# A change to a kernel

A Trainium2 kernel in raw Bass. Each change is traced through the code before it is run; then its result is given, and at the end why.

## The inputs

From the reference program:

~~~python
kernel_name = 'mk_flamingo_gated_d2_seqx_r4_47b527'
~~~

The reference program's inputs, by name, type and shape:

~~~text
x: float32 [16, 128, 512]
ctx_2048: float32 [16, 128, 512]
mask_BxS2_bk0: bool [16, 128]
g_xattn: float32 [2]
g_ffn: float32 [2]
L0_xattn_norm_w: float32 [512]
L0_xattn_wq: float32 [512, 512]
L0_xattn_wk: float32 [512, 512]
L0_xattn_wv: float32 [512, 512]
L0_xattn_wo: float32 [512, 512]
L0_xattn_wg: float32 [512, 512]
L0_ffn_weight: float32 [512, 512]
L0_ffn_bias: float32 [512]
L1_ffn_gate_w: float32 [16, 512]
L1_ffn_expert_bias: float32 [16]
L1_ffn_w1: float32 [16, 512, 352]
L1_ffn_w2: float32 [16, 352, 512]
L1_ffn_w3: float32 [16, 512, 352]
L1_ffn_sw1: float32 [512, 704]
L1_ffn_sw2: float32 [704, 512]
L1_ffn_sw3: float32 [512, 704]
~~~

## The kernel

This version passes the check below. Parts that the changes do not touch are left out, as marked.

~~~python
from contextlib import ExitStack
import concourse.bass as bass
from concourse import mybir
ALU = mybir.AluOpType
ACT = mybir.ActivationFunctionType
AX = mybir.AxisListType
F32 = mybir.dt.float32
F32R = mybir.dt.float32r
BF16 = mybir.dt.bfloat16
U8 = mybir.dt.uint8
U32 = mybir.dt.uint32
I32 = mybir.dt.int32
P = 128
NB, S, D = 16, 128, 512
KC = D // P
GB = 4
NG = NB // GB
GT = GB * S
NH, HD = 16, 32
HQ = P // HD
# ... lines 21 to 24 left out
E, I, TOPK = 16, 352, 4
EG, TOPG = 4, 2
T_ALL = NB * S
NT = T_ALL * TOPK // P + E
PADS = P
NSH = 2
UT = 4
# ... lines 32 to 37 stand in the diff
META = AT_TRIPS + 1
EARLY, XT_PAD, ROWS_PAD = 2, 2560, 432
def mm3(pe, out, lhs, rhs, first, last):
    pe.matmul(out, lhs(0), rhs(0), start=first, stop=False)
    pe.matmul(out, lhs(0), rhs(1), start=False, stop=False)
    return pe.matmul(out, lhs(1), rhs(0), start=False, stop=last)
def program(nc, x, ctx_in, mask, g_x, g_f, norm_w, wq, wk, wv, wo, wg, fw, fb,
            gate_w, ebias, w1, w2, w3, sw1, sw2, sw3, out):
    with ExitStack() as top:
        def sb(name, shape, dt=F32):
            return top.enter_context(nc.sbuf_tensor(name, shape, dt))
        X = sb("X", [P, NB, D])
# ... lines 50 to 69 left out
def row_scale(dve, c, done, tiles, eps):
    t, bst, mean = c["tmp16"][:, :, tiles], c["bst"][:, tiles, :], c["mean"][:, tiles]
    diff, squares, var, r1 = (t[:, k, :] for k in range(4))
# ... lines 73 to 92 left out
def attention_and_ternary(nc, c, x, g_x, g_f, fw, fb, ctx_in, mask, norm_w, wq, wk, wv, wo, wg, sw1, sw2, sw3):
    X, identF = c["X"], c["identF"]
    with ExitStack() as st:
        def sb(name, shape, dt=F32):
            return st.enter_context(nc.sbuf_tensor(name, shape, dt))
        def sem(name):
            return st.enter_context(nc.semaphore(name))
        def bank(name, n):
            return [st.enter_context(nc.psum_tensor(f"{name}{i}", [P, 512], F32)) for i in range(n)]
# ... lines 102 to 113 left out
        with ExitStack() as shortly:
            sraw = shortly.enter_context(nc.sbuf_tensor("shared_raw", [P, P + RAW], F32))
# ... lines 116 to 123 left out
        gs = sb("gs", [P, 2, D])
# ... lines 125 to 128 left out
        o = sb("o", [P, D])
        oT = sb("oT", [P, 2, KC, S], F32R)
        upd = sb("upd", [P, D])
        wT = sb("fwT", [P, KC, D], BF16)
        grow = sb("fgrow", [P, D])
        brow = sb("fbrow", [P, D])
        u = sb("fu", [P, D])
        uT = sb("fuT", [P, D], BF16)
# ... lines 137 to 142 left out
        ak, aq = (flat(W["k"][:, :, :, :])[:, n * 4 * D:(n + 1) * 4 * D].rearrange("p (b h d) -> p b h d", b=2, h=2) for n in range(2))
        avT = flat(W["v"][:, :, :, :])[:, 0:4 * D].rearrange("p (b h d) -> p b h d", b=2, h=2)
        as_ = flat(W["q"][:, :, :, :]).rearrange("p (m h d) -> p m h d", m=KC, h=2)
        asg = flat(kT[:, :, :, :]).rearrange("p (m d) -> p m d", m=KC)
# ... lines 147 to 153 stand in the diff
        flat_ = lambda t: t[:, :, :, :].rearrange("p b j m -> p (b j m)")
        raw = dict(k=[X[:, GB + o_, :] for o_ in range(KC)], q=[X[:, 2 * GB + o_, :] for o_ in range(KC)],
                   v=[X[:, 3 * GB + o_, :] for o_ in range(KC)], g=[t[:, 1, :, :].rearrange("p k t -> p (k t)")[:, h * D:(h + 1) * D] for t in (qT, kT) for h in range(2)],
                   o=[flat_(t)[:, h * D:(h + 1) * D] for t in (pr, pT) for h in range(2)])
# ... lines 158 to 161 left out
        NU, NH2 = NB * HQ, 2 * NB
# ... lines 163 to 196 left out
        NQ, FIRST = GB * HQ, 3
# ... lines 198 to 254 left out
        M_KINDS, X_UPD, STATS = BY_ACT + BY_DVE, ("oP", "fm"), ("sx", "st", "sf")
# ... lines 256 to 265 left out
        def wait(eng, sem_, n):
            if n > 0:
                eng.wait_ge(sem_, n)
        w_in = {n: sem(f"w_in_{n}") for n in ORDER}
        g_in, nw_in, mask_in, mg_in, b_in, c_in, f_in = (sem(n) for n in (
            "g_in", "nw_in", "mask_in", "mg_in", "b_in", "c_in", "f_in"))
        x_in = [sem(f"x_in{q}") for q in range(NG)]
        zeroed, consts, gates_bc, tg_ready, hg_ready, b_ready = (sem(n) for n in (
            "zeroed", "consts", "gates_bc", "tg_ready", "hg_ready", "b_ready"))
        m_ready, m_tr, m_col = sem("m_ready"), sem("m_tr"), sem("m_col")
        w_tr, w_hi, w_lo = sem("w_tr"), sem("w_hi"), sem("w_lo")
        seen, scales, powered, x_norm, mrow_ready = (sem(n) for n in ("seen", "scales", "powered", "x_norm", "mrow_ready"))
        t_fill, t_hi, t_lo, m_fill, m_act, m_dve = (sem(n) for n in ("t_fill", "t_hi", "t_lo", "m_fill", "m_act", "m_dve"))
        s_half, s_fill, s_out, p_exp, pv = (sem(n) for n in ("s_half", "s_fill", "s_out", "p_exp", "pv"))
        o_norm, r_out, o_hi, o_lo = (sem(n) for n in ("o_norm", "r_out", "o_hi", "o_lo"))
        added, biased, q_step, f_step, some_ok = (sem(n) for n in ("added", "biased", "q_step", "f_step", "some_ok"))
        ac_in = [sem(f"ac_in{n}") for n in range(GB)]
        a_norm, aq_hi, ak_hi, aq_lo, as_fill, as_hi, as_lo, as_used, a_scales, a_powered, a_seen, a_shift = (sem(n) for n in (
            "a_norm", "aq_hi", "ak_hi", "aq_lo", "as_fill", "as_hi", "as_lo", "as_used", "a_scales", "a_powered", "a_seen", "a_shift"))
        row_ready = sem("row_ready")
# ... lines 286 to 297 left out
        with nc.Block() as block:
            @block.sync
            def _(sp):
# ... lines 301 to 303 left out
                def load_w(n):
                    for o_ in range(KC):
                        sp.dma_start(raw[n][o_], dram[n][o_ * P:(o_ + 1) * P, :]).then_inc(w_in[n], 16)
# ... lines 307 to 327 left out
                sp.dma_start(brow[:, :], fb.rearrange("(a n) -> a n", a=1).to_broadcast([P, D])).then_inc(b_in, 16)
# ... lines 329 to 331 left out
                for s in plan:
# ... lines 333 to 344 left out
                        sp.dma_start(c["rows_d"][s[1] * P:(s[1] + 1) * P, :], rows[:, s[1], :]).then_inc(c["row_out"][s[1]], 16)
                    elif s[0] == "sw":
                        projected(sp, "g", NB - 1)
# ... lines 348 to 357 stand in the diff
                    elif s[0] == "fq" and s[1] + 1 < KC:
                        sp.wait_ge(f_step, F_STEPS * s[1] + 7)
                        load_fw(s[1] + 1)
# ... lines 361 to 364 left out
            def _(pool):
# ... lines 366 to 378 left out
                def power(i, second):
                    t, nh = c["tmp16"][:, :, scaled[i]], c["nhalf"][:, scaled[i]]
                    src, dst = (6, 5) if second else (4, 3)
                    pool.wait_ge(scales, SCALE_STEPS * i + (10 if second else 7))
                    pool.tensor_tensor(t[:, dst, :], t[:, src, :], nh, ALU.pow).then_inc(powered, 1)
# ... lines 384 to 421 left out
            def _(pe):
                def weight(n):
                    pe.wait_ge(w_in[n], 16 * KC)
                    for kc in range(KC):
                        f = KC * ORDER.index(n) + kc
                        wait(pe, w_hi, f - len(RING) + 1)
                        wait(pe, w_lo, f - len(RING) + 1)
# ... lines 429 to 432 left out
                def transposes(s, tf):
                    kind, t, bk = s[0], s[1], T[(tf - 1) % 2]
# ... lines 435 to 444 left out
                def project(s, mf):
                    kind, t, bk = s[0], s[1], M[(mf - 1) % 2]
# ... lines 447 to 456 left out
                    else:
                        w = W["o" if kind == "oP" else kind]
                        cols = slice(t % 2 * S, t % 2 * S + S)
# ... lines 460 to 465 left out
                for s in plan:
# ... lines 467 to 546 left out
                    elif kind in ("Sa", "Sb"):
                        b, half, late = t // 2, t % 2, kind == "Sb"
                        cols = slice(b % 2 * S, b % 2 * S + S)
# ... lines 550 to 594 left out
            def _(act):
                for s in plan:
# ... lines 597 to 610 left out
                    elif kind in T_KINDS:
# ... lines 612 to 625 left out
                        elif kind in SPLIT:
                            wait(act, m_fill, max(at(M_KINDS, (n, b)) for n in "gv" for b in (t // 2 * 2 - 4, t // 2 * 2 - 3)))
                            wait(act, m_fill, max(at(M_KINDS, (n, t // 2 - 2, KC - 1)) for n in "qk"))
                            dst = (xT if kind == "xT" else cT)[:, t // 2 % 2, 0, :, t % 2 * S:(t % 2 + 1) * S]
# ... lines 630 to 706 left out
            def _(dve):
# ... lines 708 to 711 left out
                def scale_a(i):
                    tiles = scaled[i]
                    t, bst = c["tmp16"][:, :, tiles], c["bst"][:, tiles, :]
                    mean, diff, squares, var, r1 = c["mean"][:, tiles], t[:, 0, :], t[:, 1, :], t[:, 2, :], t[:, 3, :]
# ... lines 716 to 723 left out
                def scale_b(i, ms_eps):
                    t = c["tmp16"][:, :, scaled[i]]
                    var, r1, ms = t[:, 2, :], t[:, 3, :], t[:, 6, :]
# ... lines 727 to 780 left out
                for s in plan:
# ... lines 782 to 844 left out
                    elif kind == "ra":
                        last = max(at(STATS, ("sx" if t < FIRST else "st", b)) for b in range(*scaled[t].indices(NB)))
# ... lines 847 to 852 left out
                    elif kind == "nm":
                        wait(dve, t_fill, at(T_KINDS, ("xT", t - 2)))
                        dve.tensor_scalar(xn[:, t % 2, :], X[:, t, :], c["mean"][:, t:t + 1], c["rstd"][:, t:t + 1],
                                          ALU.subtract, ALU.mult).then_inc(x_norm, 1)
# ... lines 857 to 885 left out
                    elif kind == "sm":
                        bk = SC[t % 2][:, :].rearrange("p (j m) -> p j m", j=HQ)
                        dve.wait_ge(s_fill, t + 1)
                        dve.tensor_reduce(mx[:, t % 2, :], bk, AX.X, ALU.max).then_inc(s_out, 1)
# ... lines 890 to 902 left out
                    elif kind == "oT":
                        hi_, lo_ = (oT[:, h, :, :].rearrange("p k t -> p (k t)") for h in range(2))
                        dve.wait_ge(o_hi, t + 1)
                        dve.tensor_tensor(lo_, o[:, :], hi_.bitcast(F32), ALU.subtract).then_inc(o_lo, 1)
def experts(nc, c, gate_w, ebias, w1, w2, w3, sw1, sw2, sw3, out):
    rows_d = c["rows_d"]
    with ExitStack() as st:
        def sb(name, shape, dt=F32):
            return st.enter_context(nc.sbuf_tensor(name, shape, dt))
        m = dict(meta=sb("m_meta", [1, META], I32),
                 pos=sb("m_pos", [P, NB, 8]), vals=sb("m_vals", [P, NB, TOPK, 3]), rows_d=rows_d, out_rows=out.rearrange("b p d -> (b p) d"),
                 stored=st.enter_context(nc.semaphore("stored")),
                 first=sb("m_first", [P, 2, D]), g_in=[st.enter_context(nc.semaphore(f"g_in{b}")) for b in range(UT)],
                 rowid=sb("m_rowid", [P, NT + UT], U32), wgt=sb("m_wgt", [P, NT + 3]),
                 W13=sb("m_W13", [P, 2, KC, 2, I], F32R), W2=sb("m_W2", [P, 2, 3, D], F32R))
        with ExitStack() as shortly:
            m["raw"] = shortly.enter_context(nc.sbuf_tensor("m_raw", [P, 2, RAW], F32))
# ... lines 920 to 925 left out
def raw13(m, place):
    return m["raw"][:, place, 0:2 * KC * I].rearrange("p a (k j i) -> p (a k) j i", k=KC, j=2)
def raw2(m, place):
    return m["raw"][:, place, 2 * KC * I:RAW].rearrange("p a (k d) -> p (a k) d", k=3)
def weights_at(eng, m, n):
    return bass.ds(eng.value_load(m["meta"][0:1, bass.ds(n + AT_PLACE, 1)], min_val=0, max_val=1), 1)
def load_expert(sp, m, w1, w3, e, place, done):
    for j, w in enumerate((w1, w3)):
        sp.dma_start(raw13(m, place)[:, :, j, :], w[bass.ds(e, 1)].rearrange("e (k p) i -> p (e k) i", p=P)).then_inc(done, 16)
def load_expert_out(sp, m, w2, e, place, done):
    sp.dma_start(raw2(m, place)[:, 0:2, :], w2[bass.ds(e, 1), 0:2 * P, :].rearrange("e (k p) i -> p (e k) i", p=P)).then_inc(done, 16)
    sp.dma_start(raw2(m, place)[0:IC[2], 2, :], w2[bass.ds(e, 1), 2 * P:I, :].rearrange("e p i -> p (e i)")).then_inc(done, 16)
# ... lines 938 to 940 left out
def row_place(m, b):
    return m["first"][:, b, :] if b < 2 else m["later"][:, b - 2, :]
def routing_and_shared_expert(nc, c, m, gate_w, ebias, w1, w2, w3, sw1, sw2, sw3):
    X = c["X"]
    with ExitStack() as st:
        def sb(name, shape, dt=F32):
            return st.enter_context(nc.sbuf_tensor(name, shape, dt))
        def sem(name):
            return st.enter_context(nc.semaphore(name))
        def bank(name, n):
# ... lines 951 to 968 stand in the diff
        selB = sb("r_selB", [P, NB, E], BF16)
        J = NT
        iE = sb("r_iE", [P, E])
# ... lines 972 to 976 left out
        spare = m["W13"][:, :, :, :, :].rearrange("p a k j i -> p (a k j i)")
# ... lines 978 to 991 left out
        free = m["W2"].rearrange("p a k d -> p (a k d)")
        spot_at = [free[:, e * P:(e + 1) * P] for e in range(E + 1)]
        spread = free[:, (E + 1) * P:(E + 1) * P + (E + 1) * (E + 1)].rearrange("p (e f) -> p e f", e=E + 1)
        spare_of, spare_t, spare_j = triB[0:E + 1, :], CP[0:E + 1, 0:P], CP[:, P:P + NT]
# ... lines 996 to 1007 stand in the diff
        early = early[:, 6 * NB * E:]
        top8 = early[:, 0:NB * 8].rearrange("p (t n) -> p t n", t=NB)
        grp = early[:, NB * 8:NB * 20].rearrange("p (n t g) -> p n t g", n=3, t=NB)
        lgT = early[0:2 * E, NB * 28 + P:NB * 28 + P + GT]
        fold = early[0:2 * E, NB * 28 + P + GT:NB * 28 + P + GT + E]
        ti = early[:, NB * 20:NB * 20 + J].bitcast(I32)
        early = before_w2
        run = early[:, 0:2 * NB * E].rearrange("p (a t e) -> p a t e", a=2, t=NB)
        big, eq = early[:, 2 * NB * E:6 * NB * E + 2 * J], early[:, 6 * NB * E + 2 * J:6 * NB * E + 2 * J + J * E]
        spare_cols = big[:, NB * TOPK * E:NB * TOPK * E + 6 * E]
        cols = spare_cols[:, 5 * E:6 * E]
        hot = sb_[:, :, :].rearrange("p t e -> p (t e)")[:, 64:64 + E + 1]
        (g_in, scales, powered, tri_ok, gt, g_hi, g_lo, bias_ps, normed, t_fill, t_hi, t_lo, logits, sig, routed,
         iotas, counted, sel_ok, meta_ok, pads_in) = (
# ... lines 1022 to 1028 stand in the diff
        lg_fill, lg_out, table_ok = sem("e_lg_fill"), sem("e_lg_out"), sem("e_table_ok")
        x13_in, x2_in, x13_hi = sem("ex13_in"), sem("ex2_in"), sem("ex13_hi")
        spare_ok, spot_set, spare_ps = (sem(f"e_{n}") for n in ("spare_ok", "spot_set", "spare_ps"))
        tab_a_set, tab_b_set, tab_used = (sem(f"e_{n}") for n in ("tab_a_set", "tab_b_set", "tab_used"))
        NU = NSH * NG
        ab_fill, a_out, b_out, h_hi, h_lo, y_fill, y_out = (sem(f"e{n}") for n in (
            "ab_fill", "a_out", "b_out", "h_hi", "h_lo", "y_fill", "y_out"))
        stored = m["stored"]
        PARTS = 4
        FIRST_LOW_AT = (3, 5, 6, 7)
        SPLIT_AT = (8, 9, 13, 14)
        EXPERT_AT = (20, 21, 22, 23)
# ... lines 1041 to 1049 stand in the diff
        with nc.Block() as block:
# ... lines 1051 to 1062 stand in the diff
                    sp.wait_ge(normed, t - NX + 1)
                    sp.dma_start(m["rows_d"][t * P:(t + 1) * P, :], xn[:, t % NX, :]).then_inc(row_out[t % NX], 16)
                sp.wait_ge(iotas, 1)
                sp.dma_start(m["rows_d"][T_ALL:T_ALL + PADS, :], zrow).then_inc(pads_in, 16)
                load_second()
                sp.wait_ge(w_lo, 2 * PARTS)
                sp.wait_ge(meta_ok, 2)
                one, two = (sp.value_load(m["meta"][0:1, at:at + 1], min_val=0, max_val=E - 1) for at in (AT_ONE, AT_TWO))
                load_expert(sp, m, w1, w3, one, slice(0, 1), x13_in)
                load_expert_out(sp, m, w2, one, slice(0, 1), x2_in)
                sp.wait_ge(ab_fill, 3 * (NG + 2))
                sp.wait_ge(x13_in, 32)
                load_expert(sp, m, w1, w3, two, slice(1, 2), x13_in)
                sp.wait_ge(x2_in, 32)
                load_expert_out(sp, m, w2, two, slice(1, 2), x2_in)
                sp.wait_ge(x13_in, 64)
                sp.wait_ge(x2_in, 64)
                for g in range(NG - 1):
                    sp.wait_ge(y_out, GB * (NU - NG + g + 1))
# ... lines 1082 to 1084 left out
            def _(pool):
                row_power(pool, c, scales, slice(3 * GB, NB), powered)
                n = 0
                def step(instr):
                    nonlocal n
# ... lines 1090 to 1095 stand in the diff
                pool.affine_select(out=tri[:, :, :], in_=tri[:, :, :], compare_op=ALU.is_gt, fill=0.0,
                                   base=0, pattern=[[1, EG], [-1, EG]], channel_multiplier=0).then_inc(tri_ok, 1)
                pool.affine_select(out=triB[:, :], in_=triB[:, :], compare_op=ALU.is_gt, fill=0.0,
                                   base=0, pattern=[[1, P]], channel_multiplier=-1).then_inc(tri_ok, 1)
                step(pool.memset(zrow, 0.0))
# ... lines 1101 to 1106 left out
                pool.wait_ge(ab_fill, 3 * NG)
# ... lines 1108 to 1119 left out
                pool.wait_ge(y_fill, GB * NG)
# ... lines 1121 to 1125 left out
                for b in range(2):
                    step(pool.tensor_copy(m["gid"][:, b:b + 1], m["rowid"][:, b:b + 1]))
                pool.wait_ge(pads_in, 16)
# ... lines 1129 to 1135 stand in the diff
                def gate():
                    pe.wait_ge(g_in, 32)
                    for k in range(KC):
                        i = pe.transpose(G[:, k * E:(k + 1) * E], gw[:, k * P:(k + 1) * P], c["identF"][0:E, 0:E])
                    i.then_inc(gt, 1)
                    pe.matmul(L[:, 0:E], c["onesF"][0:1, :], b1[:, :], start=True, stop=True).then_inc(bias_ps, 1)
                def logit(g):
# ... lines 1143 to 1148 left out
                    for k in range(KC):
                        pe.matmul(L[0:2 * E, :], gwT[:, k, :, :].rearrange("p h e -> p (h e)"), columns[g][:, 0, k, :],
                                  start=k == 0, stop=False)
                        i = pe.matmul(L[0:E, :], gwT[:, k, 0, :], columns[g][:, 1, k, :], start=False, stop=k == KC - 1)
# ... lines 1153 to 1158 left out
                def hidden(q, halves=(0, 1)):
                    u, ch = q // 3, q % 3
                    b, gr = u // NG, u % NG
                    if gr == 0 and ch == 0:
                        pe.wait_ge(w_lo, PARTS * b + 2)
# ... lines 1164 to 1176 stand in the diff
                    if u == NU - 1:
# ... lines 1178 to 1189 stand in the diff
                    pe.wait_ge(spot_set, 1)
                    for e in range(E + 1):
                        i = pe.matmul(spare_t, spread[:, e, :], spot_at[e], start=e == 0, stop=e == E)
# ... lines 1193 to 1196 left out
                def outer_last(u):
                    b = u // NG
                    spare_rows()
                    for pair in range(GB // 2):
                        for chunks in ((0, 1), (2,)):
                            pe.wait_ge(h_lo, 3 * u + chunks[-1] + 1)
                            for t in (2 * pair, 2 * pair + 1):
                                n = u * GB + t
# ... lines 1205 to 1212 stand in the diff
                    for t in tiles:
                        pe.wait_ge(tab_a_set, t + 1)
                        pe.wait_ge(tab_b_set, t + 1)
# ... lines 1216 to 1220 left out
                def tile_rows():
                    pe.wait_ge(meta_ok, 1)
                    for n in range(4):
                        i = pe.matmul(CP[0:1, n * P:(n + 1) * P], cols[:, n:n + 1], c["identF"][:, :], start=True, stop=True)
# ... lines 1225 to 1234 left out
                for t in range(EARLY, NB):
                    wait(pe, normed, t - NX + 1)
# ... lines 1237 to 1252 left out
                logit(NG - 1)
                hidden(3)
                logit_rows(NG - 1)
                for u in range(NU):
                    if u:
                        for q in range(3 * u + 1, min(3 * u + 4, 3 * NU)):
# ... lines 1259 to 1267 left out
                            if q == 3 * NU - 2:
                                spare_tokens()
                    outer(u)
            @block.scalar
            def _(act):
# ... lines 1273 to 1294 stand in the diff
                    if t >= NX:
                        wait(act, t_fill, t - NX + 1 - EARLY)
                        act.wait_ge(row_out[t % NX], 16 * (t // NX))
                    act.activation(xn[:, t % NX, :], X[:, t, :], ACT.Identity, scale=c["rstd"][:, t:t + 1],
                                   bias=c["mean"][:, t:t + 1]).then_inc(normed, 1)
                norm(NX)
                for t in range(EARLY, NB):
                    act.wait_ge(t_fill, t + 1 - EARLY)
                    act.activation(columns[t // GB][:, 0, :, t % GB * P:(t % GB + 1) * P], T[t % 2][:, :].rearrange("p (k n) -> p k n", k=KC),
                                   ACT.Copy).then_inc(t_hi, 1)
# ... lines 1305 to 1309 left out
                    if t == 3:
                        act.wait_ge(gt, 1)
                        act.activation(gwT[:, :, 0, :], G.rearrange("p (k e) -> p k e", k=KC), ACT.Copy).then_inc(g_hi, 1)
# ... lines 1313 to 1316 left out
                    if t == 2 * GB - 1:
                        act.wait_ge(w_lo, PARTS)
# ... lines 1319 to 1323 left out
                act.wait_ge(logits, NG)
                act.activation(s, LR.rearrange("p (t e) -> p t e", t=NB), ACT.Sigmoid).then_inc(sig, 1)
                for q in range(3, 3 * NU):
                    gated(q)
                    if q == SPLIT_AT[0]:
                        act.wait_ge(pads_in, 16)
                        for b in range(NX):
                            act.wait_ge(row_out[b], 16 * NB // NX)
# ... lines 1332 to 1337 left out
                    if q in EXPERT_AT:
# ... lines 1339 to 1341 left out
                        act.activation(m["W13"][:, 0, k, :, :], r13[:, k, :, :], ACT.Copy).then_inc(x13_hi, 1)
            @block.vector
            def _(dve):
# ... lines 1345 to 1355 left out
                gm, gr, gs = grp[:, 0, :, :], grp[:, 1, :, :], grp[:, 2, :, :]
# ... lines 1357 to 1359 left out
                filled, begin, passed, both, cand, col = (spare_cols[:, n * E:(n + 1) * E] for n in range(6))
                here, nxt, half = (col[:, n:n + 1] for n in (4, 5, 6))
                def best_groups():
# ... lines 1363 to 1367 left out
                    mine, other = gm.unsqueeze(3).to_broadcast(full), gm.unsqueeze(2).to_broadcast(full)
# ... lines 1369 to 1445 left out
                def table_rows():
# ... lines 1447 to 1462 left out
                    dve.tensor_tensor(lo, weight, hi, ALU.subtract).then_inc(sel_ok, 1)
# ... lines 1464 to 1479 left out
                def spreads():
                    both = [P, E + 1, E + 1]
                    dve.wait_ge(y_fill, GB * NG)
# ... lines 1483 to 1497 left out
                def tile_columns():
                    mine = tok[:, 0:1]
# ... lines 1500 to 1508 left out
                    step(dve.tensor_tensor(far, far, iE[:, :], ALU.add),
                         dve.tensor_reduce(new, begin, AX.X, ALU.add),
                         dve.tensor_reduce(place, both, AX.X, ALU.add),
# ... lines 1512 to 1529 left out
                        .then_inc(meta_ok, 1)
                def split_lo(n, b=1):
                    raw, hi, lo = part(b, n)
# ... lines 1533 to 1545 stand in the diff
                    if t == GB:
                        dve.wait_ge(powered, 1)
                        shift(dve, c, slice(3 * GB, NB)).then_inc(shifted, 1)
                    dve.wait_ge(t_hi, t + 1 - EARLY)
                    dve.tensor_tensor(columns[t // GB][:, 1, :, t % GB * P:(t % GB + 1) * P], T[t % 2][:, :].rearrange("p (k n) -> p k n", k=KC),
                                      columns[t // GB][:, 0, :, t % GB * P:(t % GB + 1) * P].bitcast(F32), ALU.subtract).then_inc(t_lo, 1)
                    if t == 3:
                        dve.wait_ge(g_hi, 1)
                        dve.tensor_tensor(gwT[:, :, 1, :], G.rearrange("p (k e) -> p k e", k=KC),
                                          gwT[:, :, 0, :].bitcast(F32), ALU.subtract).then_inc(g_lo, 1)
# ... lines 1556 to 1564 left out
                for u in range(NU):
                    for ch in range(3):
                        q = 3 * u + ch
                        if q > 2:
# ... lines 1569 to 1576 left out
                            if q == 12:
                                dve.wait_ge(ab_fill, 3 * NG)
# ... lines 1579 to 1585 left out
                            dve.tensor_tensor(m["W13"][:, 1, k, :, :], r13[:, k, :, :], m["W13"][:, 0, k, :, :].bitcast(F32),
                                              ALU.subtract)
# ... lines 1588 to 1594 left out
                    for t in range(GB):
# ... lines 1596 to 1600 left out
                        wait(dve, y_out, n - NG * GB + 1)
                        dve.scalar_tensor_tensor(out=X[:, tt, :], in0=Y[n % 2][:, :], scalar=c["tg"][:, 3:4],
                                                 in1=X[:, tt, :], op0=ALU.mult, op1=ALU.add).then_inc(y_out, 1)
def expert_tiles(nc, c, m, w1, w2, w3):
    identF = c["identF"]
    with ExitStack() as st:
        def sb(name, shape, dt=F32):
            return st.enter_context(nc.sbuf_tensor(name, shape, dt))
        def sem(name):
            return st.enter_context(nc.semaphore(name))
        def bank(name, n):
            return [st.enter_context(nc.psum_tensor(f"{name}{i}", [P, 512], F32)) for i in range(n)]
        rowid, wgt, W13, W2 = (m[n] for n in ("rowid", "wgt", "W13", "W2"))
# ... lines 1614 to 1619 left out
        sl = sb("t_sl", [P, I])
        h = sb("t_h", [P, 3 * P])
        hT = sb("t_hT", [P, 2, 3, P], F32R)
        ys = sb("t_ys", [P, UT, D])
        H1, H3, Y = bank("t_H1", 2), bank("t_H3", 2), bank("t_Y", 2)
        TX, TH = bank("t_TX", 1)[0], bank("t_TH", 1)[0]
        wcol_set, zeroed = sem("wcol_set"), sem("t_zeroed")
        r13_in, r2_in, w13_hi, w13_lo, w2_hi, w2_lo = (sem(f"t_{n}") for n in ("r13_in", "r2_in", "w13_hi", "w13_lo", "w2_hi", "w2_lo"))
        tx_fill, tx_hi, tx_lo, h_fill, silu, hmul, th_fill, th_hi, th_lo, y_fill, y_evac, scattered = (
            sem(f"t_{n}") for n in ("tx_fill", "tx_hi", "tx_lo", "h_fill", "silu", "hmul", "th_fill", "th_hi", "th_lo",
                                    "y_fill", "y_evac", "scattered"))
        g_in = m["g_in"]
        sc_done = sem("t_sc_done")
        own_pool, own_act, own_dve, own_sp = c["passed_pool"], c["passed_act"], c["passed_dve"], c["passed_sp"]
        with nc.Block() as block:
            @block.sync
            def _(sp):
# ... lines 1637 to 1639 left out
                with sp.Fori(0, TRIPS) as i:
                    in_use = sp.value_load(m["meta"][0:1, bass.ds(i + AT_USE, 1)], min_val=0, max_val=1)
                    with sp.If(in_use):
                        for b in range(UT):
                            n = i * UT + b
                            first = sp.value_load(m["meta"][0:1, bass.ds(n, 1)], min_val=0, max_val=1)
# ... lines 1646 to 1670 left out
            def _(pool):
                pool.sem_inc(scattered, UT)
                last = slice((NG - 1) * GT, NG * GT)
# ... lines 1674 to 1704 left out
            def _(pe):
                def tx(turn, b):
                    pe.wait_ge(g_in[b % UT], 16 * turn)
                    for k in range(KC):
                        x_ = pe.transpose(TX[:, k * P:(k + 1) * P], row_place(m, b % UT)[:, k * P:(k + 1) * P], identF[:, :])
                    x_.then_inc(tx_fill, 1)
                def y(b):
                    for ch in range(3):
                        x_ = mm3(pe, Y[(b - 1) % 2][:, :], lambda j: hT[0:IC[ch], j, ch, :],
# ... lines 1714 to 1717 left out
                with pe.Fori(0, TRIPS) as i:
                    in_use = pe.value_load(m["meta"][0:1, bass.ds(i + AT_USE, 1)], min_val=0, max_val=1)
                    with pe.If(in_use):
                        for b in range(UT):
                            n = i * UT + b
                            pe.wait_ge(tx_lo, n + 1)
                            for k in range(KC):
                                pe.wait_ge(w13_lo, 4 * n + k + 1)
                                for jx, jw in ((0, 0), (0, 1), (1, 0)):
                                    for bk, j in ((H1, 0), (H3, 1)):
                                        x_ = pe.matmul(bk[b % 2][:, 0:I], xT[:, b % 2, jx, k, :], W13[:, jw, k, j, :],
# ... lines 1729 to 1737 left out
                            for ch in range(3):
                                x_ = pe.transpose(TH[:, ch * P:(ch + 1) * P], h[:, ch * P:(ch + 1) * P], identF[:, :])
# ... lines 1740 to 1745 left out
            def _(act):
# ... lines 1747 to 1759 left out
                with act.Fori(0, TRIPS) as i:
                    in_use = act.value_load(m["meta"][0:1, bass.ds(i + AT_USE, 1)], min_val=0, max_val=1)
                    with act.If(in_use):
                        first = act.value_load(m["meta"][0:1, bass.ds(i * UT, 1)], min_val=0, max_val=1)
                        for b in range(UT):
                            n = i * UT + b
                            this, first = first, act.value_load(m["meta"][0:1, bass.ds(n + 1, 1)], min_val=0, max_val=1)
# ... lines 1767 to 1794 left out
            def _(dve):
# ... lines 1796 to 1810 left out
                with dve.Fori(0, TRIPS) as i:
                    in_use = dve.value_load(m["meta"][0:1, bass.ds(i + AT_USE, 1)], min_val=0, max_val=1)
                    with dve.If(in_use):
                        first = dve.value_load(m["meta"][0:1, bass.ds(i * UT, 1)], min_val=0, max_val=1)
                        for b in range(UT):
                            n = i * UT + b
                            this, first = first, dve.value_load(m["meta"][0:1, bass.ds(n + 1, 1)], min_val=0, max_val=1)
# ... lines 1818 to 1865 left out
~~~

## The check

Each version is built for the chip and then run in the instruction-level simulator with its race detector on. The run must end, and the outputs must be finite and agree with the reference within bounds. A version can fail by a data race, a semaphore race, a deadlock, NaN or inf, wrong values, a read of memory that it has not written, or a refusal by the build. The simulator fills memory that was never written with NaN and refuses most reads of bytes that still belong to an earlier tile. The race detector takes semaphore waits and drains, with what follows from them, as order. Queue order serves between TensorE's matmuls and transposes, except in the row-tile case below; on another engine it does not order a compute instruction's write after an earlier compute instruction's read, whatever the distance. It also counts as data races, when nothing orders them, two engines on one PSUM bank and 32-partition quadrant, reads included; two matmuls from different row tiles of one tiling mode into one bank and quadrant; and two Pool instructions in which different Q7 cores both read or both write the same 16 partitions, the cores being counted from each operand's start partition. A wait on an engine's compute instruction covers its earlier compute instructions. Most reads of SBUF or PSUM bytes last written under another tensor's name are refused, padding included.

## Change 1, to the kernel above

~~~diff
--- before.py
+++ after.py
@@ -32,6 +32,8 @@
 TRIPS = NT // UT
 SCALE_STEPS = 11
 IC = [P, P, I - 2 * P]
+HALF = P // 2
+I0, I1 = 2 * P + HALF, 3 * P
 RAW = 2 * KC * I + 3 * D
 AT_FIRST, AT_NEXT, AT_PLACE, AT_USE = 0, NT + 1, 2 * NT + 1, 3 * NT + 2
 AT_ONE, AT_TWO, AT_TRIPS = AT_USE + TRIPS, AT_USE + TRIPS + 1, AT_USE + TRIPS + 2
@@ -147,7 +149,7 @@
         aCX = [CT[:, n, :] for n in range(2)] + [qT[:, 0, :, :].rearrange("p k t -> p (k t)")[:, n * D:(n + 1) * D] for n in range(2)]
         axn = xn
         s13 = sraw[:, P:P + 2 * KC * I].rearrange("p (j k i) -> p j k i", j=2, k=KC)
-        c["shared_raw"] = (s13[:, 0, :, :], s13[:, 1, :, :], sraw[:, P + 2 * KC * I:P + RAW].rearrange("p (k d) -> p k d", k=3))
+        c["shared_raw"] = (s13[:, 0, :, 0:I0], s13[:, 1, :, 0:I0], sraw[:, P + 2 * KC * I:P + RAW].rearrange("p (k d) -> p k d", k=3))
         T, M, SC = bank("T", 2), bank("M", 2), bank("SC", 2)
         O, REC = bank("O", 1)[0], bank("REC", 1)[0]
         mask_f = dg[0:NB, :]
@@ -348,10 +350,12 @@
                         projected(sp, "v", NB - 1)
                         projected(sp, "k", NB // 2 - 1)
                         r1, r3, r2 = c["shared_raw"]
-                        sp.dma_start(r1, sw1[:, 0:I].rearrange("(k p) i -> p k i", p=P)).then_inc(c["sw13_in"], 16)
-                        sp.dma_start(r3, sw3[:, 0:I].rearrange("(k p) i -> p k i", p=P)).then_inc(c["sw13_in"], 16)
-                        sp.dma_start(r2[:, 0:2, :], sw2[0:2 * P, :].rearrange("(k p) i -> p k i", p=P)).then_inc(c["sw2_in"], 16)
-                        sp.dma_start(r2[0:IC[2], 2, :], sw2[2 * P:I, :]).then_inc(c["sw2_in"], 16)
+                        sp.dma_start(r1[:, :, 0:2 * P], sw1[:, HALF:I0].rearrange("(k p) i -> p k i", p=P)).then_inc(c["sw13_in"], 16)
+                        sp.dma_start(r1[:, :, 2 * P:I0], sw1[:, 0:HALF].rearrange("(k p) i -> p k i", p=P)).then_inc(c["sw13_in"], 16)
+                        sp.dma_start(r3, sw3[:, 0:I0].rearrange("(k p) i -> p k i", p=P)).then_inc(c["sw13_in"], 16)
+                        sp.dma_start(r2[:, 0:2, :], sw2[HALF:I0, :].rearrange("(k p) i -> p k i", p=P)).then_inc(c["sw2_in"], 16)
+                        for p0 in (0, HALF):
+                            sp.dma_start(r2[p0:p0 + HALF, 2, :], sw2[0:HALF, :]).then_inc(c["sw2_in"], 16)
                     elif s[0] == "cT" and s[1] % 2 and s[1] + 1 < NB:
                         sp.wait_ge(t_fill, at(T_KINDS, s))
                         load_ctx(s[1] // 2 + 1)
@@ -951,18 +955,22 @@
             return [st.enter_context(nc.psum_tensor(f"{name}{i}", [P, 512], F32)) for i in range(n)]
         XT = sb("XT", [P, NG, 2, KC, GT], F32R)
         columns = [c["XT0"]] + [XT[:, g, :, :, :] for g in range(1, NG)]
-        r13, r2 = raw13(m, slice(0, 1)), raw2(m, slice(0, 1))
-        r1, r3 = r13[:, :, 0, :], r13[:, :, 1, :]
-        W1, W3, W2 = [m["W13"][:, :, :, 0, :]], [m["W13"][:, :, :, 1, :]], [m["W2"][:, :, :, :]]
-        sl = m["first"]
-        h = sb("eh", [P, 1, D])
+        r13 = raw13(m, slice(0, 1))
+        second = m["raw"][:, 0, :]
+        r1, r3 = (second[:, n * KC * I1:(n + 1) * KC * I1].rearrange("p (k i) -> p k i", k=KC) for n in range(2))
+        r2 = second[:, 2 * KC * I1:2 * KC * I1 + 2 * D].rearrange("p (k d) -> p k d", k=2)
+        r2_last = second[:, 0:D]
+        both = m["W13"].rearrange("p a k j i -> p a k (j i)")
+        W1, W3, W2 = [both[:, :, :, 0:I0]], [both[:, :, :, I0:2 * I0]], [m["W2"][:, :, :, :]]
+        W_PAIR = both[:, :, :, 2 * P:3 * P]
+        sl = h = m["first"]
         hT = sb("ehT", [P, 2, 3, GT], F32R)
         A, B, Y = bank("eA", 2), bank("eB", 2), bank("eY", 2)
         T = Y
         L, CP = bank("eL", 1)[0], bank("eC", 1)[0]
         G, CT_, PT = CP[:, 0:KC * E], CP[:, 0:NB * E], CP[:, NB * E:2 * NB * E]
         LR = PT
-        gw = h[0:E, 0, :]
+        gw = h[0:E, 1, :]
         gwT = sb("egwT", [P, KC, 2, E], F32R)
         b1 = sb("eb1", [1, E])
         triB = sb("r_triB", [P, P], BF16)
@@ -996,12 +1004,11 @@
         NX = 4
         with ExitStack() as shortly:
             before_w1, before_w3, before_w2 = (shortly.enter_context(nc.sbuf_tensor(f"before_{n}", [P, w], F32))[:, :]
-                                               for n, w in (("w1", 2 * KC * I), ("w3", 2 * KC * I), ("w2", 6 * D)))
-        for W_, n, k, w in ((W1, "W1", KC, I), (W3, "W3", KC, I), (W2, "W2", 3, D)):
+                                               for n, w in (("w1", 2 * KC * I1), ("w3", 2 * KC * I1), ("w2", 6 * D)))
+        for W_, n, k, w in ((W1, "W1", KC, I1), (W3, "W3", KC, I1), (W2, "W2", 3, D)):
             W_.append(sb(f"e{n}1", [P, 2, k, w], F32R))
-        early = before_w1
         xn = c["rows"]
-        zrow = early[:, NX * D:(NX + 1) * D]
+        zrow = before_w1[:, 2 * KC * I1 - D:]
         early = before_w3
         above, same, before0, before1, s, sel = (
             early[:, n * NB * E:(n + 1) * NB * E].rearrange("p (t e) -> p t e", t=NB) for n in range(6))
@@ -1022,7 +1029,7 @@
             sem(f"e_{n}") for n in ("g_in", "scales", "powered", "tri", "gt", "g_hi", "g_lo", "bias_ps", "normed",
                                     "t_fill", "t_hi", "t_lo", "logits", "sig", "routed", "iotas", "counted", "sel_ok",
                                     "meta_ok", "pads_in"))
-        shifted = sem("e_shifted")
+        shifted, padded, w2_last_in = sem("e_shifted"), sem("e_padded"), sem("ew2_last_in")
         meta_ps = sem("e_meta_ps")
         row_out = c["row_out"]
         w13_in, w2_in, w_hi, w_lo = sem("ew13_in"), sem("ew2_in"), sem("ew_hi"), sem("ew_lo")
@@ -1041,9 +1048,12 @@
         TABLE_AT = {12 + n: (2 * n, 2 * n + 1) for n in range(NB // 2)}
         def part(b, n):
             q1, q3, q2 = (r1, r3, r2) if b else c["shared_raw"]
-            raw, dst, pp, ks = ((q1, W1[b], P, slice(0, KC)), (q3, W3[b], P, slice(0, KC)), (q2, W2[b], P, slice(0, 2)),
-                                (q2, W2[b], IC[2], slice(2, 3)))[n]
-            return raw[0:pp, ks, :], dst[0:pp, 0, ks, :], dst[0:pp, 1, ks, :]
+            last = r2_last if b else q2[HALF:P, 2, :]
+            raw, dst = ((q1, W1[b]), (q3, W3[b]), (q2[:, 0:2, :], W2[b][:, :, 0:2, :]),
+                        (last, W2[b][:, :, 2, :] if b else W2[b][HALF:P, :, 2, :]))[n]
+            return raw, dst[:, 0], dst[:, 1]
+        def paired(q):
+            return q < 3 * NG and q % 3 == 2
         def wait(eng, s_, n):
             if n > 0:
                 eng.wait_ge(s_, n)
@@ -1051,12 +1061,11 @@
             @block.sync
             def _(sp):
                 def load_second():
-                    b = 1
-                    cols = slice(b * I, (b + 1) * I)
-                    sp.dma_start(r1[:, :, :], sw1[:, cols].rearrange("(k p) i -> p k i", p=P)).then_inc(w13_in, 16)
-                    sp.dma_start(r3[:, :, :], sw3[:, cols].rearrange("(k p) i -> p k i", p=P)).then_inc(w13_in, 16)
-                    sp.dma_start(r2[:, 0:2, :], sw2[b * I:b * I + 2 * P, :].rearrange("(k p) i -> p k i", p=P)).then_inc(w2_in, 16)
-                    sp.dma_start(r2[0:IC[2], 2, :], sw2[b * I + 2 * P:(b + 1) * I, :]).then_inc(w2_in, 16)
+                    sp.dma_start(r1[:, :, :], sw1[:, I0:2 * I].rearrange("(k p) i -> p k i", p=P)).then_inc(w13_in, 16)
+                    sp.dma_start(r3[:, :, :], sw3[:, I0:2 * I].rearrange("(k p) i -> p k i", p=P)).then_inc(w13_in, 16)
+                    sp.dma_start(r2, sw2[I0:I0 + 2 * P, :].rearrange("(k p) i -> p k i", p=P)).then_inc(w2_in, 16)
+                    sp.wait_ge(w_lo, PARTS + 1)
+                    sp.dma_start(r2_last, sw2[I0 + 2 * P:2 * I, :]).then_inc(w2_last_in, 16)
                 sp.dma_start(gw, gate_w).then_inc(g_in, 16)
                 sp.dma_start(b1[:, :], ebias.rearrange("(a n) -> a n", a=1)).then_inc(g_in, 16)
                 for t in range(NX, NB):
@@ -1090,6 +1099,8 @@
                     n += 1
                     instr.then_inc(iotas, 1)
                     pool.wait_ge(iotas, n)
+                pool.memset(hT[0:HALF, 0, 2, :].bitcast(F32), 0.0).then_inc(padded, 1)
+                pool.memset(W2[0][0:HALF, 0, 2, :].bitcast(F32), 0.0).then_inc(padded, 1)
                 pool.memset(tri[:, :, :], 1.0).then_inc(tri_ok, 1)
                 pool.memset(triB[:, :], 1.0).then_inc(tri_ok, 1)
                 pool.wait_ge(tri_ok, 2)
@@ -1129,7 +1140,7 @@
                 for b in range(NX):
                     pool.wait_ge(row_out[b], 16 * NB // NX)
                 for b in range(2):
-                    pool.wait_ge(b_out, 3 * NU - 1 + b)
+                    pool.wait_ge(h_lo, 3 * NU - 1 + b)
                     gather(pool, m, b)
             @block.tensor
             def _(pe):
@@ -1164,13 +1175,27 @@
                     if b == 0 and ch == 0:
                         pe.wait_ge(t_lo, GB * (gr + 1) - EARLY)
                     wait(pe, b_out, q - 1)
-                    cols = slice(ch * P, ch * P + IC[ch])
-                    for W_, bk in [((W1[b], A[q % 2]), (W3[b], B[q % 2]))[n] for n in halves]:
+                    if paired(q):
+                        if 0 in halves:
+                            for k in range(KC):
+                                x_ = mm3(pe, A[q % 2][:, :], lambda j: W_PAIR[:, j, k, :],
+                                         lambda j: columns[gr][:, j, k, :], k == 0, k == KC - 1)
+                            x_.then_inc(ab_fill, 1)
+                        return
+                    at1, at3 = ch * P, ch * P + (0 if b else HALF)
+                    for W_, bk, at in [((W1[b], A[q % 2], at1), (W3[b], B[q % 2], at3))[n] for n in halves]:
                         for k in range(KC):
-                            x_ = mm3(pe, bk[0:IC[ch], :], lambda j: W_[:, j, k, cols],
+                            x_ = mm3(pe, bk[:, :], lambda j: W_[:, j, k, at:at + P],
                                      lambda j: columns[gr][:, j, k, :], k == 0, k == KC - 1)
                     if 1 in halves:
                         x_.then_inc(ab_fill, 1)
+                def product(bank_, u, t, ch):
+                    cols, w = slice(t * P, (t + 1) * P), W2[u // NG]
+                    if paired(3 * u + ch):
+                        for j in range(2):
+                            x_ = pe.matmul(bank_[:, :], hT[:, j, ch, cols], w[:, j, ch, :], start=False, stop=j == 1)
+                        return x_
+                    return mm3(pe, bank_[:, :], lambda j: hT[:, j, ch, cols], lambda j: w[:, j, ch, :], ch == 0, ch == 2)
                 def outer(u):
                     b = u // NG
                     pe.wait_ge(w_lo, PARTS * (b + 1))
@@ -1178,12 +1203,13 @@
                         outer_last(u)
                         return
                     pe.wait_ge(h_lo, 3 * u + 3)
+                    if u == 0:
+                        pe.wait_ge(padded, 2)
                     for t in range(GB):
                         n = u * GB + t
                         wait(pe, y_out, n - 1)
                         for ch in range(3):
-                            x_ = mm3(pe, Y[n % 2][:, :], lambda j: hT[0:IC[ch], j, ch, t * P:(t + 1) * P],
-                                     lambda j: W2[b][0:IC[ch], j, ch, :], ch == 0, ch == 2)
+                            x_ = product(Y[n % 2], u, t, ch)
                         x_.then_inc(y_fill, 1)
                 def spare_tokens():
                     pe.wait_ge(spare_ok, 2)
@@ -1205,8 +1231,7 @@
                                 if chunks[0] == 0:
                                     pe.wait_ge(y_out, n - 1)
                                 for ch in chunks:
-                                    x_ = mm3(pe, Y[n % 2][:, :], lambda j: hT[0:IC[ch], j, ch, t * P:(t + 1) * P],
-                                             lambda j: W2[b][0:IC[ch], j, ch, :], ch == 0, ch == 2)
+                                    x_ = product(Y[n % 2], u, t, ch)
                                 if chunks[-1] == 2:
                                     x_.then_inc(y_fill, 1)
                 def tables(tiles):
@@ -1273,22 +1298,26 @@
                 def split_hi(b, n):
                     raw, hi, _ = part(b, n)
                     if b:
-                        act.wait_ge(w13_in if n < 2 else w2_in, 32)
+                        act.wait_ge((w13_in, w13_in, w2_in, w2_last_in)[n], 32 if n < 2 else 16)
                     else:
-                        act.wait_ge(c["sw13_in"] if n < 2 else c["sw2_in"], 32)
+                        act.wait_ge(c["sw13_in"] if n < 2 else c["sw2_in"], 48)
+                    if b == 0 and n == PARTS - 1:
+                        act.activation(W2[0][0:HALF, 1, 2, :], c["shared_raw"][2][0:HALF, 2, :], ACT.Copy)
                     act.activation(hi, raw, ACT.Copy).then_inc(w_hi, 1)
                 def logits_out(g):
                     act.wait_ge(lg_fill, g + 1)
                     wait(act, logits, g)
                     act.activation(lgT, L[0:2 * E, :], ACT.Copy).then_inc(lg_out, 1)
                 def gated(q):
-                    n = IC[q % 3]
+                    mine = slice(HALF, P) if paired(q) else slice(0, P)
                     act.wait_ge(ab_fill, q + 1)
-                    wait(act, b_out, q - 1)
-                    act.activation(sl[0:n, q % 2, :], A[q % 2][0:n, :], ACT.Silu).then_inc(a_out, 1)
+                    wait(act, h_lo, q - 1)
+                    act.activation(sl[mine, q % 2, :], A[q % 2][0:HALF if paired(q) else P, :], ACT.Silu).then_inc(a_out, 1)
                     act.wait_ge(b_out, q + 1)
                     wait(act, y_fill, GB * (q // 3))
-                    act.activation(hT[0:n, 0, q % 3, :], h[0:n, 0, :], ACT.Copy).then_inc(h_hi, 1)
+                    if paired(q):
+                        act.activation(hT[mine, 1, 2, :], h[mine, q % 2, :], ACT.Copy)
+                    act.activation(hT[mine, 0, q % 3, :], h[mine, q % 2, :], ACT.Copy).then_inc(h_hi, 1)
                 def norm(t):
                     if t == 3 * GB:
                         act.wait_ge(shifted, 1)
@@ -1533,13 +1562,13 @@
                     dve.wait_ge(w_hi, PARTS * b + n + 1)
                     dve.tensor_tensor(lo, raw, hi.bitcast(F32), ALU.subtract).then_inc(w_lo, 1)
                 def gated(q):
-                    n = IC[q % 3]
+                    mine = slice(HALF, P) if paired(q) else slice(0, P)
                     dve.wait_ge(a_out, q + 1)
-                    wait(dve, h_lo, q)
-                    dve.tensor_tensor(h[0:n, 0, :], B[q % 2][0:n, :], sl[0:n, q % 2, :], ALU.mult).then_inc(b_out, 1)
+                    dve.tensor_tensor(h[mine, q % 2, :], (A if paired(q) else B)[q % 2][mine, :], sl[mine, q % 2, :],
+                                      ALU.mult).then_inc(b_out, 1)
                     dve.wait_ge(h_hi, q + 1)
-                    dve.tensor_tensor(hT[0:n, 1, q % 3, :], h[0:n, 0, :], hT[0:n, 0, q % 3, :].bitcast(F32),
-                                      ALU.subtract).then_inc(h_lo, 1)
+                    dve.tensor_tensor(hT[0:HALF if paired(q) else P, 1, q % 3, :], h[mine, q % 2, :],
+                                      hT[mine, 0, q % 3, :].bitcast(F32), ALU.subtract).then_inc(h_lo, 1)
                 dve.tensor_tensor(fold, c["identF"][0:2 * E, 0:E], c["identF"][0:2 * E, E:2 * E], ALU.add).then_inc(g_lo, 1)
                 row_scale(dve, c, scales, slice(3 * GB, NB), 1e-5)
                 for t in range(EARLY, NB):
~~~

### Trace

1. Hunks in order.
 - Constants: HALF=64, I0=320, I1=384.
 - `c["shared_raw"]` is narrowed to 320 columns; the attention-phase SP loads put three DMAs on `sw13_in` and three on `sw2_in`.
 - Routing tensors: `second`, `r1`, `r3`, `r2`, `r2_last`, `both`, `W_PAIR`; `sl = h = m["first"]`, `eh` is gone, `gw` moves to `h[0:E, 1, :]`.
 - `before_w1`, `before_w3` and the eW11/eW31 tensors widen; `zrow` moves.
 - New semaphores `padded` and `w2_last_in`; `part` and `paired`; `load_second` gains a wait.
 - Two Pool memsets; the gather wait changes from `b_out` to `h_lo`.
 - PE `hidden`, `product`, `outer`; ACT `split_hi`, `gated`; DVE `gated`.

2. Split of the hidden dimension. The two shared halves become 320 and 704-320=384 columns: chunks 128, 128, 64 and 128, 128, 128. W1[0] holds sw1 columns 64..319, then 0..63; W3[0] holds sw3 0..319. For ch=0, `at1`=0 gives sw1 64..191, and `at3`=64 gives sw3 64..191. For ch=1 both give 192..319. `W_PAIR` is columns 256..383 of the joined 704: W1's 256..319 (sw1 0..63) and W3's first 64 (sw3 0..63). Bank A at q=2 then holds the gate on partitions 0..63 and the other factor on 64..127. sw2 rows 64..319 fill r2 chunks 0 and 1, and rows 0..63 are loaded twice into chunk 2. Indices agree.

3. Does the paired chunk still yield three products? After the memsets and copies, hT j=0 holds zero on rows 0..63 and h_hi on 64..127; j=1 holds h_lo on 0..63 (DVE's output `hT[0:HALF, 1, 2]`) and h_hi on 64..127. W2[0] j=0 holds zero, then w_hi; j=1 holds w_hi on 0..63 (ACT's copy of `c["shared_raw"][2][0:HALF, 2, :]`) and w_lo on 64..127. `product` runs j=0 and j=1: h_hi·w_hi, then h_lo·w_hi + h_hi·w_lo. It is `mm3`'s sum in two matmuls; `start=False` follows ch=0's start in the same bank. Values hold.

4. Semaphore counts of the first half. Three DMAs of 16 give 48 on each semaphore, and `split_hi(0, n)` waits 48. No partial count is relied on. ACT's extra W2 copy precedes the `w_hi` increment of n=3; DVE waits on that before `w_lo`, and `outer` waits `w_lo` 4. Ordered.

5. Second half in `m["raw"]`. r1 takes words 0..1535, r3 1536..3071, r2 3072..4095, inside RAW=4352. `r2_last` reuses 0..511, which r1 held. Could its DMA land early? `sp.wait_ge(w_lo, PARTS + 1)` is the fifth lo split, that of r1 (n=0, the first in SPLIT_AT order); DVE waited on `w_hi` for it, so ACT's read is also done. Could SP block for ever? The fifth split needs `w13_in` 32, already issued above the wait. ACT's n=3 waits `w2_last_in` 16; n=2 waits `w2_in` 16, now one DMA. The expert load overwrites the place only after `w_lo` 8. Closed.

6. Shared buffer `sl = h`. ACT at q writes `sl[mine, q % 2]`; the previous user is q-2. `wait(act, h_lo, q - 1)` means lo of q-2 is complete: at q=2 it is 1, at q=12 it is 11, at q=23 it is 22. DVE multiplies in place, equal access patterns, after `a_out` q+1. ACT reads h after `b_out` q+1; DVE's subtract waits `h_hi` q+1. The removed DVE wait on `h_lo` q protected a single-slot h; now slot q%2 reaches DVE only through `a_out`, hence through `h_lo` q-1. ACT's wait looks two chunks back on DVE, and ACT already waited `b_out` q, so no cycle forms.

7. PSUM in the paired chunk. ACT reads A partitions 0..63, then DVE reads 64..127 after `a_out`. PE's refill at q+2 waits `b_out` q+1, incremented by that DVE read. Quadrants also differ. DVE's inputs both start at 64, so the Trainium skill's hang for two SBUF inputs in different quadrants does not arise, nor in the subtract (h and hT at 64, output at 0). Partition-shifted outputs start at 0 or 64; each operand takes its partitions from dim 0.

8. Zero rows. The hT memset (rows 0..63, j=0, ch=2) and the W2[0] memset each increment `padded`; PE waits 2 at u=0. For u<4 ACT writes only 64..127 there, so the zeros survive. The first full write is q=14, behind `y_fill` 16, which follows PE's wait. Pool's neighbours: each operand starts at partition 0, so the same Q7 core owns each 16 partitions. Is a float32 memset into a float32r tensor legal for the later matmul? Zero is exact in either form and the operand is read as float32r; the Trainium skill does not say that a producer's dtype is checked. This stays a small build risk.

9. `gw` now sits in `first[0:16, 1, :]`. PE's transposes read it, and ACT waits `gt` at t==3. First overwrite is `sl` slot 1 at q=1, behind `ab_fill` 2. The placement of `gate()` and of the first `gated` calls is in left-out lines. At the end, gather b=0 waits `h_lo` 23 (q=22, slot 0) and b=1 waits 24 (q=23, slot 1); lo completion follows ACT's and DVE's reads of those slots. This is stronger than `b_out`, as in-place h needs.

10. `hidden` with halves: for a paired q, half 0 computes all and increments `ab_fill`, half 1 returns. Calls that split halves stand in left-out lines; increments stay one per q.

11. Early overlays. `zrow` is words 2560..3071 of `before_w1`, in W1[1]'s lo part (1536..3071). Its DMA is covered by ACT's `pads_in` wait before the first split, then `w_hi`. W3[1]'s hi grows to 0..1535, adding only `sel`'s last 128 columns; its first 128 were already there. W2[1] n=3 now covers 128 partitions, and `r2_last` fills all 128 rows (704-576=128). Same-named tensors write every byte read.

12. Space: `eh` gives back 2048 bytes; W1 and W3 of the second half add 256 words, 1024 bytes each. Net zero at the end of that group. Tensors between move down 2048 bytes; whether one now lies over the live `shared_raw` bytes depends on left-out allocations.

13. Weighing: no certain fault is met. The riskiest new access is the `r2_last` DMA over r1's bytes, closed by `sp.wait_ge(w_lo, PARTS + 1)`; next is in-place `sl`/`h`, closed by `wait(act, h_lo, q - 1)`. Residual risks are the float32 memset and the moved addresses. The forecast is that the version passes.

Verdict before the run: it passes the check (chance of passing: 76 in 100).

### Result

The version passed the check. It also gave the right result on a Trainium2 chip.

## Why change 1 passed

A near version failed with a semaphore race:

~~~text
SemaphoreRace: Activation (I-10072) waits for semaphore $209 ew2_in >= 16, which can be met by SP (I-8522) (incremented it to 16) and also by SP (I-8524) (incremented it to 32): on hardware the wait may pass after either.
~~~

From that version to this one:

~~~diff
--- before.py
+++ after.py
@@ -1030,5 +1030,5 @@
                                     "t_fill", "t_hi", "t_lo", "logits", "sig", "routed", "iotas", "counted", "sel_ok",
                                     "meta_ok", "pads_in"))
-        shifted, padded = sem("e_shifted"), sem("e_padded")
+        shifted, padded, w2_last_in = sem("e_shifted"), sem("e_padded"), sem("ew2_last_in")
         meta_ps = sem("e_meta_ps")
         row_out = c["row_out"]
@@ -1066,5 +1066,5 @@
                     sp.dma_start(r2, sw2[I0:I0 + 2 * P, :].rearrange("(k p) i -> p k i", p=P)).then_inc(w2_in, 16)
                     sp.wait_ge(w_lo, PARTS + 1)
-                    sp.dma_start(r2_last, sw2[I0 + 2 * P:2 * I, :]).then_inc(w2_in, 16)
+                    sp.dma_start(r2_last, sw2[I0 + 2 * P:2 * I, :]).then_inc(w2_last_in, 16)
                 sp.dma_start(gw, gate_w).then_inc(g_in, 16)
                 sp.dma_start(b1[:, :], ebias.rearrange("(a n) -> a n", a=1)).then_inc(g_in, 16)
@@ -1299,5 +1299,5 @@
                     raw, hi, _ = part(b, n)
                     if b:
-                        act.wait_ge(w13_in if n < 2 else w2_in, 16 if n == 2 else 32)
+                        act.wait_ge((w13_in, w13_in, w2_in, w2_last_in)[n], 32 if n < 2 else 16)
                     else:
                         act.wait_ge(c["sw13_in"] if n < 2 else c["sw2_in"], 48)
~~~

The second half's output weights arrive in two loads. `r2` is issued at once. `r2_last` reuses words 0..511 of `m["raw"]`, so it follows `sp.wait_ge(w_lo, PARTS + 1)`.

That wait protects r1's bytes but says nothing about whether `r2` has landed. ACT's n=2 split reads `r2`, so its wait must not pass before that load has landed. The near version put both loads on `w2_in` and waited 16 for n=2. Its message says the wait `ew2_in >= 16` can be met by I-8522 (to 16) and by I-8524 (to 32). These are `r2` and `r2_last`, SP's first two increments of `w2_in` in the printed code.

The passing version increments `w2_last_in` with the second load and picks `(w13_in, w13_in, w2_in, w2_last_in)[n]`. So `w2_in` ends at 16 and `w2_last_in` at 16, from one DMA each, and `w13_in` 32 is the total of its two.

The deciding rule comes from the message: a wait may not be satisfiable by an increment that it does not count and that is ordered neither after the wait nor after the increments that it counts. The wait for `w_lo` 5 gives `r2_last` neither order. The Trainium skill's DMA page agrees. A DMA's 16 is counted from engines finishing independently, so two in flight on one semaphore can fill the count before the first has fully landed. The passing version was also right on a chip; no chip run of the near one is shown.

The trace in hindsight. Step 5 decided it: `r2_last` waits for `w_lo` 5, and "n=2 waits `w2_in` 16, now one DMA", with `w2_last_in` 16 for n=3. Step 13 named the SP wait as closing the riskiest access; the near version kept that wait and still failed, so the separate semaphore mattered as well. The result settles step 8's doubt about the float32 memset and step 12's about moved addresses. Steps 9, 10 and 12 rested on left-out lines (the `gate()` placement, split-half calls, allocations), as did step 5's SPLIT_AT order.

To carry over. When one load of a group is split off behind a later wait, check that the later load's increment is ordered after each smaller wait on the group's semaphore, or after the increments which that wait counts, or give it its own semaphore, since ordering the overwritten bytes does not order the two loads' completions.
